# A change to a kernel

A Trainium2 kernel in raw Bass. Each change is traced through the code before it is run; then its result is given, and at the end why.

## The inputs

From the reference program:

~~~python
kernel_name = 'mk_vit_tower_postln_d4_tok_img768_r4_12778d'
~~~

The reference program's inputs, by name, type and shape:

~~~text
x: float32 [16, 3, 128, 128]
L0_tok_W: float32 [192, 768]
L0_attn_Wqkv: float32 [576, 192]
L0_attn_Wproj: float32 [192, 192]
L0_attn_Wv: float32 [16, 256]
L0_attn_bv: float32 [16]
L0_ffn_ln1_w: float32 [192]
L0_ffn_ln1_b: float32 [192]
L0_ffn_ln2_w: float32 [192]
L0_ffn_ln2_b: float32 [192]
L0_ffn_attn_qkv_w: float32 [192, 576]
L0_ffn_attn_qkv_b: float32 [576]
L0_ffn_attn_proj_w: float32 [192, 192]
L0_ffn_attn_proj_b: float32 [192]
L0_ffn_w_g: float32 [192, 8]
L0_ffn_exp_fc_w: float32 [8, 192, 768]
L0_ffn_exp_fc_b: float32 [8, 1, 768]
L0_ffn_exp_proj_w: float32 [8, 768, 192]
L0_ffn_exp_proj_b: float32 [8, 1, 192]
L1_attn_Wq: float32 [192, 192]
L1_attn_bq: float32 [192]
L1_attn_Wk: float32 [192, 192]
L1_attn_bk: float32 [192]
L1_attn_Wv: float32 [192, 192]
L1_attn_bv: float32 [192]
L1_attn_Wo: float32 [192, 192]
L1_attn_bo: float32 [192]
L1_ffn_gate_w: float32 [192, 16]
L1_ffn_gate_b: float32 [16]
L1_ffn_fc1_w: float32 [16, 192, 384]
L1_ffn_fc1_b: float32 [16, 384]
L1_ffn_ln_w: float32 [16, 384]
L1_ffn_ln_b: float32 [16, 384]
L1_ffn_fc2_w: float32 [16, 384, 192]
L1_ffn_fc2_b: float32 [16, 192]
L2_attn_Wqkv: float32 [192, 576]
L2_attn_bqkv: float32 [576]
L2_attn_Wb1: float32 [192, 128]
L2_attn_Wb2: float32 [128, 60]
L2_attn_temperature: float32 [1]
L2_attn_Wproj: float32 [192, 192]
L2_attn_bproj: float32 [192]
L2_attn_ln_w: float32 [192]
L2_attn_ln_b: float32 [192]
L2_attn_mn_w: float32 [16]
L2_attn_mn_b: float32 [16]
L2_ffn_gate_w: float32 [8, 192]
L2_ffn_w13: float32 [8, 1024, 192]
L2_ffn_w2: float32 [8, 192, 512]
L2_ffn_norm_w: float32 [8, 192]
L3_attn_qkv_w: float32 [3, 192, 192]
L3_attn_c_proj_w: float32 [192, 192]
L3_ffn_weight_t: int8 [192, 192]
L3_ffn_bias: float32 [192]
~~~

## The kernel

This version passes the check below. Parts that the changes do not touch are left out, as marked.

~~~python
import math
from contextlib import ExitStack
import numpy as np
import concourse.bass as bass
from concourse import mybir
P = 128
IMAGES, PATCHES = 16, 64
TOKENS = IMAGES * PATCHES
TILES = TOKENS // P
C = 192
KH = C // 2
HEADS, HD = 12, 16
BLOCKS = 3
PAIRS = HEADS // 2
PATCH_IN = 768
KT_PATCH = PATCH_IN // P
BANK = 512
LN_EPS = 1e-5
# ... lines 19 to 48 left out
CAPACITY = TOKENS * 2 * 5 // (4 * 8)
SLOTS = 8 * CAPACITY
ROW_TILES = ((0, P), (P, P), (2 * P, CAPACITY - 2 * P))
CHOICES = 3
# ... lines 53 to 82 left out
def allocate(nc, ctx):
    k = Core()
    k.nc = nc
    def sb(name, shape, dt=F32):
        return ctx.enter_context(nc.sbuf_tensor(name, shape, dt))
    k.S = Signals(nc, ctx)
    k.const = sb("const", [P, CONST_WIDTH])
    k.small = sb("small", [KH + 1, 2, SMALL_WIDTH])
    k.wattn = sb("wattn", [KH + 1, 2, 4 * C])
    k.h = sb("h", [P, TILES, C])
    k.x1 = sb("x1", [P, TILES, C])
    k.ht = sb("ht", [KH + 1, 2, TOKENS])
    k.xs = [sb(f"xs{u}", [P, C]) for u in (0, 1)]
    k.ys = [sb(f"ys{u}", [P, C]) for u in (0, 1)]
    k.ln = {}
    for tag in ("in_", "out_"):
# ... lines 99 to 104 left out
    k.minus_half = sb("minus_half", [P, 2 * HEADS])
    k.ps = ctx.enter_context(nc.psum_tensor("ps", [P, 8, BANK], F32))
    return k
def bank(k, b):
    return k.ps[:, b, :]
def banks(k, b, n):
    return k.ps[:, b:b + n, :].rearrange("p b c -> p (b c)")
def load_constants(nc, k, io):
    S = k.S
    with nc.Block() as block:
# ... lines 115 to 120 left out
        def _(pool):
            nc.gpsimd.memset(k.minus_half[:, :], -0.5)
# ... lines 123 to 126 left out
def embed(nc, k, io):
    S = k.S
    with ExitStack() as own:
        xt = own.enter_context(nc.sbuf_tensor("patches_t", [P, KT_PATCH, TOKENS], F32))
# ... lines 131 to 133 left out
        def _(sp):
            sp.dma_start(w[:, :, :], io["w_embed"]).then_inc(S["w_embed_loaded"], 16)
            for kt in range(0, KT_PATCH, 2):
                sp.dma_start(xt[:, kt, :], io["patches_t"][kt]).then_inc(S[f"patches_loaded{kt}"], 16)
        @block.scalar
        def _(act):
            for kt in range(1, KT_PATCH, 2):
                act.dma_start(xt[:, kt, :], io["patches_t"][kt]).then_inc(S[f"patches_loaded{kt}"], 16)
        @block.tensor
        def _(pe):
            pe.wait_ge(S["w_embed_loaded"], 16)
            for kt in range(KT_PATCH):
                pe.wait_ge(S[f"patches_loaded{kt}"], 16)
                for t in range(TILES):
                    last = nc.tensor.matmul(bank(k, t)[:, 0:C], xt[:, kt, t * P:(t + 1) * P], w[:, kt, :],
                                            start=(kt == 0), stop=(kt == KT_PATCH - 1))
# ... lines 150 to 154 left out
def ln_stats(nc, k, dve, row, tile, tag, eps=LN_EPS):
    S, b = k.S, k.ln[tag]
    nc.vector.bn_stats(b.stats[:, :], row).then_inc(S[tag + "stats_ready"], 1)
    dve.wait_ge(S[tag + "stats_ready"], tile + (S.at(tag + "stats_ready") + 1))
    nc.vector.memset(b.pause[:, :], 0.0)
    nc.vector.bn_aggr(b.meanvar[:, :], b.stats[:, :]).then_inc(S[tag + "meanvar_ready"], 1)
    dve.wait_ge(S[tag + "meanvar_ready"], tile + (S.at(tag + "meanvar_ready") + 1))
    nc.vector.tensor_scalar_add(b.vareps[:, :], b.meanvar[:, 1:2], eps).then_inc(S[tag + "vareps_ready"], 1)
def ln_power(nc, k, pool, tile, tag):
    S, b = k.S, k.ln[tag]
    pool.wait_ge(S[tag + "vareps_ready"], tile + (S.at(tag + "vareps_ready") + 1))
    nc.gpsimd.tensor_tensor(b.rstd[:, :], b.vareps[:, :], k.minus_half[:, 0:1], ALU.pow).then_inc(S[tag + "rstd_ready"], 1)
def ln_apply(nc, k, dve, dst, src, tile, tag):
    S, b = k.S, k.ln[tag]
    dve.wait_ge(S[tag + "rstd_ready"], tile + (S.at(tag + "rstd_ready") + 1))
    return nc.vector.tensor_scalar(dst, src, b.meanvar[:, 0:1], b.rstd[:, :], ALU.subtract, ALU.mult)
LN_SIGNALS = ("stats_ready", "meanvar_ready", "vareps_ready", "rstd_ready")
def tile_of(t, tile):
    return t[:, bass.ds(tile, 1), :].rearrange("p a c -> p (a c)")
def allocate_attention(nc, k, ctx, tag):
    def two(name, shape):
        return [ctx.enter_context(nc.sbuf_tensor(f"{tag}{name}{u}", shape, F32)) for u in (0, 1)]
    a = Core()
    a.xt = two("xt", [KH + 1, 2, P])
    a.qkv = two("qkv", [P, 3, C])
    a.wide = two("wide", [P, 3, HEADS, 2, HD])
    a.qt = two("qt", [P, BLOCKS, P])
    a.kt = two("kt", [P, BLOCKS, 4, PATCHES])
    a.vd = two("vd", [P, PAIRS, 2, 2, HD])
    a.sc = two("sc", [P, HEADS, PATCHES])
    a.pr = two("pr", [P, HEADS, PATCHES])
    a.prt = two("prt", [P, PAIRS, P])
# ... lines 187 to 191 left out
    a.os = two("os", [P, HEADS, HD])
    a.ot = two("ot", [KH + 1, 2, P])
    a.t24 = two("t24", [P, 2 * HEADS])
    a.r24 = two("r24", [P, 2 * HEADS])
    a.tmp = two("tmp", [P, 2, HEADS, HD])
    a.tmp2 = two("tmp2", [P, 2, HEADS, HD])
# ... lines 198 to 201 left out
def clear_attention(nc, k, slots=False):
    a, S = k.a, k.S
    with nc.Block() as block:
# ... lines 205 to 215 left out
        def _(dve):
            for u in (0, 1):
                nc.vector.memset(a.kt[u][:, :, :, :], 0.0)
                nc.vector.memset(a.vd[u][:, :, :, :, :], 0.0)
# ... lines 220 to 232 stand in the diff
    raw = kind == "softmax"
    two = (0, 1)
    score_read = "p_ready" if kind == "linear" else "masked"
# ... lines 236 to 241 stand in the diff
            kft = [own.enter_context(nc.sbuf_tensor(f"kft{u}", [KH, 2, P], F32)) for u in two]
            prod = [own.enter_context(nc.sbuf_tensor(f"prod{u}", [P, HEADS, HD, HD], F32)) for u in two]
        block = own.enter_context(nc.Block())
        def n(name, tile, each=1, more=0):
            return tile * each + (S.at(name) + more + 1)
        @block.sync
        def _(sp):
            sp.dma_start(k.wattn[:, :, :], io["wattn"][layer]).then_inc(S["wattn_loaded"], 16)
            if ahead is not None:
                ahead(sp)
            if kind == "segments":
                sp.dma_start(bil_w[:, :, :], io["bil_w"]).then_inc(S["bil_w_loaded"], 16)
        @block.tensor
        def _(pe):
            pe.wait_ge(S["wattn_loaded"], S.at("wattn_loaded") + 16)
# ... lines 257 to 277 stand in the diff
                    tile = s - 2
                    pe.wait_ge(S[weights_ready], n(weights_ready, tile))
                    if not (isinstance(tile, int) and tile == 0):
                        pe.wait_ge(S["y_ready"], n("y_ready", tile - 1))
                    for p in range(PAIRS):
                        last = nc.tensor.transpose(turned_p[:, p * P:(p + 1) * P],
                                                   a.pr[u][:, 2 * p:2 * p + 2, :].rearrange("p h t -> p (h t)"), ident)
# ... lines 285 to 290 stand in the diff
                        for f in two:
                            out = banks(k, 1, 2)[:, c * 256:c * 256 + C]
                            last = nc.tensor.matmul(out, a.xt[u][0:KH + f, f, :],
                                                    k.wattn[0:KH + f, f, c * C:(c + 1) * C],
                                                    start=(f == 0), stop=(f == 1))
                    last.then_inc(S["qkv_projected"], 1)
                if in_c:
                    pe.wait_ge(S["prt_ready"], n("prt_ready", s - 2))
                    for p in range(PAIRS):
                        last = nc.tensor.matmul(bank(k, 7)[:, p * 64:(p + 1) * 64], a.prt[u][:, p, :],
# ... lines 301 to 312 stand in the diff
                            pe.wait_ge(S["bil_used"], n("bil_used", s, 6, c - 3))
# ... lines 314 to 326 stand in the diff
                    for m in range(BLOCKS):
                        nc.tensor.transpose(bank(k, 0)[:, m * P:(m + 1) * P],
                                            wide[:, 0, m * P:(m + 1) * P], ident)
                    for m in range(BLOCKS):
                        nc.tensor.matmul(bank(k, 1)[:, m * PATCHES:(m + 1) * PATCHES],
                                         wide[:, 1, m * P:(m + 1) * P], const(k, "fold64"),
# ... lines 333 to 358 stand in the diff
                    nc.scalar.activation(a.prt[u][:, :, :].rearrange("p a t -> p (a t)"), turned_p,
                                         ACT.Copy).then_inc(S["prt_ready"], 1)
                if in_a:
                    act.wait_ge(S["qkv_projected"], n("qkv_projected", s))
                    src = k.ps[:, 1:3, :].rearrange("p b (c x) -> p (b c) x", c=2)
                    if raw:
                        for b in two:
                            r = slice(64 * b, 64 * b + 64)
                            last = nc.scalar.activation(a.wide[u][r, :, :, b, :],
                                                        src[r, 0:3, 0:C].rearrange("p c (h d) -> p c h d", d=HD), ACT.Copy)
                        last.then_inc(S["wide_ready"], 1)
                    else:
                        nc.scalar.activation(a.qkv[u][:, :, :], src[:, 0:3, 0:C], ACT.Copy).then_inc(S["qkv_ready"], 1)
                    if kind == "segments":
                        act.wait_ge(S["k_turned"], n("k_turned", s))
                        nc.scalar.activation(kft[u][:, :, :].rearrange("p f t -> p (f t)"), bank(k, 0)[0:KH, 0:2 * P],
                                             ACT.Copy).then_inc(S["kft_ready"], 1)
                    if kind == "linear":
                        act.wait_ge(S["clipped"], n("clipped", s))
                        nc.scalar.activation(a.tmp2[u][:, :, :, :], a.tmp[u][:, :, :, :], ACT.Exp).then_inc(S["elu_exp"], 1)
                if in_b and kind != "linear":
# ... lines 380 to 421 stand in the diff
            heads = [P, HEADS, HD]
            score = scores.rearrange("p (h t) -> p h t", t=PATCHES)
            def input_rows(s, u):
                if pre_ln:
                    ln_stats(nc, k, dve, tile_of(k.h, s), s, "in_")
                    ln_apply(nc, k, dve, k.xs[u][:, :], tile_of(k.h, s), s, "in_").then_inc(S["x_ready"], 1)
                else:
                    nc.vector.tensor_copy(k.xs[u][:, :], tile_of(k.h, s)).then_inc(S["x_ready"], 1)
            def bilinear_values(s, u):
                dve.wait_ge(S["qkv_ready"], n("qkv_ready", s))
                for c in range(6):
                    dve.wait_ge(S["bil_ready"], n("bil_ready", s, 6, c))
                    v0 = a.qkv[u][:, 2, 32 * c:32 * c + 32].rearrange("p (h d) -> p h d", h=2)
                    nc.vector.tensor_tensor(
                        prod[u][:, 2 * c:2 * c + 2, :, :], bank(k, c % 3).rearrange("p (h e j) -> p h e j", h=2, e=HD),
                        bcast(v0.unsqueeze(2), [P, 2, HD, HD]), ALU.mult).then_inc(S["bil_used"], 1)
                dve.wait_ge(S["bil_used"], n("bil_used", s, 6, 5))
                nc.vector.tensor_reduce(a.tmp[u][:, 0, :, :].rearrange("p h e -> p (h e)"),
                                        prod[u][:, :, :, :].rearrange("p h e j -> p (h e) j"),
                                        AX.X, ALU.add).then_inc(S["v_summed"], 1)
                dve.wait_ge(S["v_summed"], n("v_summed", s))
                for b in two:
                    r = slice(64 * b, 64 * b + 64)
                    nc.vector.tensor_tensor(a.wide[u][r, 2, :, b, :], a.tmp[u][r, 0, :, :],
                                            bcast(const(k, "bv")[r, :].unsqueeze(1), [64, HEADS, HD]), ALU.add)
                    last = nc.vector.tensor_copy(a.wide[u][r, 0:2, :, b, :],
                                                 a.qkv[u][r, 0:2, :].rearrange("p c (h d) -> p c h d", d=HD))
                last.then_inc(S["wide_ready"], 1)
            def positive_keys(s, u):
                dve.wait_ge(S["qkv_ready"], n("qkv_ready", s))
                nc.vector.tensor_scalar_min(a.tmp[u][:, :, :, :].rearrange("p c h d -> p (c h d)"),
                                            a.qkv[u][:, 0:2, :].rearrange("p c x -> p (c x)"), 0.0).then_inc(S["clipped"], 1)
                g = tile_of(a.gate1, s)
                for b in two:
# ... lines 456 to 461 stand in the diff
                    for c in two:
                        last = nc.vector.scalar_tensor_tensor(
                            out=a.wide[u][r, c, :, b, :], in0=a.qkv[u][r, c, :].rearrange("p (h d) -> p h d", d=HD),
                            scalar=0.0, in1=a.tmp2[u][r, c, :, :], op0=ALU.max, op1=ALU.add)
                last.then_inc(S["wide_ready"], 1)
            def rotated_keys(s, u):
# ... lines 468 to 474 stand in the diff
                dve.wait_ge(S["square_sums"], n("square_sums", s))
                nc.vector.tensor_scalar(a.t24[u][:, :], a.r24[u][:, :], 1.0 / HD, 1.1920928955078125e-07,
                                        ALU.mult, ALU.add).then_inc(S["ms_ready"], 1)
# ... lines 478 to 483 stand in the diff
                dve.wait_ge(S["normed"], n("normed", s))
                half = [P, 2 * HEADS, HD // 2]
# ... lines 486 to 489 left out
                x4 = a.tmp[u][:, :, :, :].rearrange("p c h (s d) -> p (c h s) d", s=2)
# ... lines 491 to 493 left out
                for b in two:
                    r = slice(64 * b, 64 * b + 64)
                    last = nc.vector.tensor_tensor(a.wide[u][r, 0:2, :, b, :], a.tmp[u][r, :, :, :], a.tmp2[u][r, :, :, :], ALU.add)
                last.then_inc(S["wide_ready"], 1)
            def masked_maximum(s, u):
                dve.wait_ge(S["scored"], n("scored", s))
                if kind in ("softmax", "rotary"):
# ... lines 501 to 504 left out
                if kind == "linear":
                    nc.vector.tensor_tensor(a.pr[u][:, :, :], score, bcast(const(k, "causal01").unsqueeze(1), every),
                                            ALU.mult).then_inc(S["p_ready"], 1)
                if kind == "segments":
# ... lines 509 to 526 left out
            def weights(s, u):
                if kind in ("softmax", "rotary"):
                    dve.wait_ge(S["exped"], n("exped", s))
                    nc.vector.tensor_reduce(a.sum[u][:, :], a.pr[u][:, :, :], AX.X, ALU.add).then_inc(S["sum_ready"], 1)
                    dve.wait_ge(S["sum_ready"], n("sum_ready", s))
                    nc.vector.reciprocal(a.rsum[u][:, :], a.sum[u][:, :]).then_inc(S["rsum_ready"], 1)
                if kind == "linear":
                    dve.wait_ge(S["p_ready"], n("p_ready", s))
                    nc.vector.tensor_reduce(a.sum[u][:, :], a.pr[u][:, :, :], AX.X, ALU.add).then_inc(S["sum_ready"], 1)
                    dve.wait_ge(S["sum_ready"], n("sum_ready", s))
                    nc.vector.tensor_scalar_add(a.max[u][:, :], a.sum[u][:, :], 1e-6).then_inc(S["max_ready"], 1)
                    dve.wait_ge(S["max_ready"], n("max_ready", s))
                    nc.vector.reciprocal(a.rsum[u][:, :], a.max[u][:, :]).then_inc(S["rsum_ready"], 1)
                if kind == "segments":
                    dve.wait_ge(S["exped"], n("exped", s))
                    w4 = a.seg[u][:, :, 0:4].rearrange("p h (s t) -> p h s t", t=2)
                    nc.vector.tensor_tensor(w4, a.segp[u][:, :, 0:4].rearrange("p h (s t) -> p h s t", t=2),
                                            bcast(a.segp[u][:, :, 4:6].unsqueeze(3), [P, HEADS, 2, 2]), ALU.add).then_inc(S["w32"], 1)
                    nc.vector.tensor_tensor(a.sc[u][:, :, :], bcast(const(k, "tail01").unsqueeze(1), every),
                                            bcast(a.segp[u][:, :, 7:8], every), ALU.mult).then_inc(S["tail_ready"], 1)
                    dve.wait_ge(S["w32"], n("w32", s))
                    nc.vector.tensor_tensor(a.seg[u][:, :, 0:4], a.seg[u][:, :, 0:4],
                                            bcast(a.segp[u][:, :, 6:7], [P, HEADS, 4]), ALU.add).then_inc(S["w64"], 1)
                    nc.vector.tensor_reduce(a.sum[u][:, :], a.segp[u][:, :, :], AX.X, ALU.add).then_inc(S["sum_ready"], 1)
                    dve.wait_ge(S["w64"], n("w64", s))
                    dve.wait_ge(S["tail_ready"], n("tail_ready", s))
                    nc.vector.tensor_tensor(a.pr[u][:, :, :].rearrange("p h (s t) -> p h s t", t=SEG),
                                            a.sc[u][:, :, :].rearrange("p h (s t) -> p h s t", t=SEG),
                                            bcast(a.seg[u][:, :, 0:4].unsqueeze(3), [P, HEADS, 4, SEG]),
                                            ALU.add).then_inc(S["p_ready"], 1)
                    dve.wait_ge(S["sum_ready"], n("sum_ready", s))
                    nc.vector.reciprocal(a.rsum[u][:, :], a.sum[u][:, :]).then_inc(S["rsum_ready"], 1)
            def normalised(s, u):
                dve.wait_ge(S["rsum_ready"], n("rsum_ready", s))
                dve.wait_ge(S["mixed"], n("mixed", s))
                o = bank(k, 7)[:, 0:2 * C].rearrange("p (h b d) -> p h b d", b=2, d=HD)
                for b in two:
                    r = slice(64 * b, 64 * b + 64)
                    last = nc.vector.tensor_tensor(a.os[u][r, :, :], o[r, :, b, :],
                                                   bcast(a.rsum[u][r, :].unsqueeze(2), [64, HEADS, HD]), ALU.mult)
                last.then_inc(S["o_scaled" if kind == "linear" else "os_ready"], 1)
                if kind == "linear":
                    dve.wait_ge(S["o_scaled"], n("o_scaled", s))
                    nc.vector.tensor_reduce(a.hs[u][:, :], a.os[u][:, :, :], AX.X, ALU.add).then_inc(S["hsum"], 1)
                    dve.wait_ge(S["hsum"], n("hsum", s))
                    nc.vector.scalar_tensor_tensor(out=a.os[u][:, :, :], in0=a.os[u][:, :, :], scalar=float(HD),
# ... lines 573 to 575 left out
                    nc.vector.tensor_tensor(a.hsq[u][:, :, :], a.os[u][:, :, :], a.os[u][:, :, :],
                                            ALU.mult).then_inc(S["hsquared"], 1)
                    dve.wait_ge(S["hsquared"], n("hsquared", s))
                    nc.vector.tensor_reduce(a.hs[u][:, :], a.hsq[u][:, :, :], AX.X, ALU.add).then_inc(S["hsqsum"], 1)
# ... lines 580 to 585 stand in the diff
                    dve.wait_ge(S["hnormed"], n("hnormed", s))
                    nc.vector.tensor_tensor(a.os[u][:, :, :], a.os[u][:, :, :],
                                            bcast(const(k, "mn_w").unsqueeze(1), heads), ALU.mult).then_inc(S["hweighted"], 1)
# ... lines 589 to 628 stand in the diff
            "projected", "y_ready", "rsum_ready", "sum_ready", "max_ready"]
    both += ["in_" + x for x in LN_SIGNALS if pre_ln] + ["out_" + x for x in LN_SIGNALS if not keep]
    if kind != "softmax":
        both.append("qkv_ready")
    both += ["p_ready"] if kind == "linear" else ["centred", "exped", "masked"]
    if kind == "segments":
        both.append("p_ready")
    S.passed(wattn_loaded=16, **dict.fromkeys(both, TILES))
def turn(nc, k, source, target, kind="raw"):
    S = k.S
    two = (0, 1)
    block_of = k.nc.Block()
    with block_of as block:
        def n(name, i, u):
            return i * 2 + (S.at(name) + u + 1)
        @block.vector
        def _(dve):
            with dve.Fori(0, TILES // 2) as i:
                for u in two:
                    tile = i * 2 + u
                    row = tile_of(source, tile)
                    if kind == "ln2":
                        ln_stats(nc, k, dve, row, tile, "in_")
                        dve.wait_ge(S["x_turned"], n("x_turned", i, u))
                        ln_apply(nc, k, dve, k.xs[u][:, :], row, tile, "in_").then_inc(S["x_ready"], 1)
                        dve.wait_ge(S["x_ready"], n("x_ready", i, u))
                        nc.vector.tensor_copy(tile_of(k.rows, tile), k.xs[u][:, :])
# ... lines 656 to 658 left out
        if kind != "raw":
            @block.gpsimd
            def _(pool):
                with pool.Fori(0, TILES // 2) as i:
                    for u in two:
                        ln_power(nc, k, pool, i * 2 + u, "in_")
        @block.tensor
        def _(pe):
            pe.sem_inc(S["x_turned"], 2)
            with pe.Fori(0, TILES // 2) as i:
                for u in two:
                    pe.wait_ge(S["x_ready"], n("x_ready", i, u))
                    pe.wait_ge(S["turned_free"], n("turned_free", i, u))
                    for f in two:
                        last = nc.tensor.transpose(bank(k, u)[0:KH, f * P:(f + 1) * P],
                                                   k.xs[u][:, f * KH:(f + 1) * KH], const(k, "ident"))
                    last.then_inc(S["x_turned"], 1)
        @block.scalar
        def _(act):
            act.sem_inc(S["turned_free"], 2)
            with act.Fori(0, TILES // 2) as i:
                for u in two:
                    act.wait_ge(S["x_turned"], n("x_turned", i, u + 2))
                    for f in two:
# ... lines 683 to 687 left out
                        else:
                            last = nc.scalar.activation(dst, src, ACT.Copy)
# ... lines 690 to 693 left out
    S, a = k.S, k.a
# ... lines 695 to 753 left out
def route(nc, k, layer, io):
    S = k.S
# ... lines 756 to 759 left out
    with ExitStack() as own:
# ... lines 761 to 772 left out
        place, has_room, slot = [sb(nm, [P, top, TILES]) for nm in ("place", "has_room", "slot")]
# ... lines 774 to 783 left out
        def _(pe):
# ... lines 785 to 801 left out
            nc.tensor.matmul(out, const(k, "earlier"), src[:, 0:width, 0:TILES, :].rearrange("p c t e -> p c (t e)"),
                             start=True, stop=False)
# ... lines 804 to 809 left out
            if layer == 1:
                pe.wait_ge(S["tiles_ready"], 1)
                nc.tensor.matmul(bank(k, 3)[:, 16:16 + E], tiles_row[:, :], const(k, "earlier")[0:E, 0:E],
                                 start=True, stop=True).then_inc(S["started"], 1)
                pe.wait_ge(S["combine_ready"], 1)
                for t in range(TILES):
                    last = nc.tensor.transpose(banks(k, 0, 2)[0:E, t * P:(t + 1) * P], k.combine[:, t, :], const(k, "ident"))
# ... lines 817 to 853 left out
        def _(dve):
# ... lines 855 to 921 left out
            if layer == 1:
# ... lines 923 to 941 left out
                nc.vector.tensor_copy(k.slot[:, :, :], slot[:, :, :]).then_inc(S["slots_ready"], 1)
# ... lines 943 to 960 left out
            else:
# ... lines 962 to 972 left out
                nc.vector.tensor_copy(k.slot[:, 0:2, :], slot[:, 0:2, :]).then_inc(S["slots_ready"], 1)
# ... lines 974 to 983 left out
    S.passed(logits_done=1, route_gap=1, route_exp=1, route_step=route.steps,
             prefix_ready=1, ranked=1, slots_ready=1, rows_sent=16 * top * TILES)
def allocate_experts(nc, k, ctx):
    def sb(name, shape):
        return ctx.enter_context(nc.sbuf_tensor(name, shape, F32))
# ... lines 989 to 995 left out
    k.slot = ctx.enter_context(nc.sbuf_tensor("slot", [P, CHOICES, TILES], U32))
# ... lines 997 to 1011 left out
def sorted_experts(nc, k):
    S = k.S
    H = MOES["l1"]["up"] * P
    N = SORTED
    two = (0, 1)
# ... lines 1017 to 1024 left out
    with ExitStack() as own:
        sb = lambda nm, shape: own.enter_context(nc.sbuf_tensor("sorted_" + nm, shape, F32))
        rows = [sb(f"rows{u}", [P, C]) for u in two]
        xt = [sb(f"xt{u}", [KH + 1, 2, P]) for u in two]
# ... lines 1029 to 1061 left out
        def _(pool):
            def step(s, u, low):
                if low < N:
                    pool.wait_ge(S["tile_vareps"], at(s))
                    nc.gpsimd.tensor_tensor(rstd[u][:, :], vareps[u][:, :], k.minus_half[:, 0:1], ALU.pow).then_inc(S["tile_rstd"], 1)
# ... lines 1067 to 1077 left out
                    last = nc.tensor.transpose(bank(k, u)[0:KH, f * P:(f + 1) * P], rows[u][:, f * KH:(f + 1) * KH], const(k, "ident"))
# ... lines 1079 to 1087 left out
                        last = nc.tensor.transpose(bank(k, 4 + u)[:, m * P:(m + 1) * P], normed[u][:, m * P:(m + 1) * P], const(k, "ident"))
# ... lines 1089 to 1112 left out
        def _(act):
            def take_rows(tile, u, low):
# ... lines 1115 to 1119 left out
                nc.scalar.activation(xt[u][0:KH, :, :].rearrange("p f t -> p (f t)"), bank(k, u)[0:KH, 0:2 * P],
                                     ACT.Copy).then_inc(S["tile_xt"], 1)
            def step(s, u, low):
                if low >= 2:
# ... lines 1124 to 1126 left out
                    nc.scalar.activation(hidt[u][:, :], bank(k, 4 + u)[:, 0:H], ACT.Copy).then_inc(S["tile_hidt"], 1)
# ... lines 1128 to 1137 left out
        def _(dve):
# ... lines 1139 to 1162 left out
            nc.vector.memset(xt[1][KH:KH + 1, :, :], 1.0).then_inc(S["ones_set"], 1)
            in_time(dve, step, 4, N - 2)
def rms_rows(nc, k):
    S = k.S
    with ExitStack() as own:
# ... lines 1168 to 1171 left out
        def _(pool):
            pool.wait_ge(S["rms_sums_ready"], 3)
            nc.gpsimd.tensor_tensor(rstd[:, :], sums[:, :], k.minus_half[:, 0:TILES], ALU.pow).then_inc(S["rms_rstd_ready"], 1)
# ... lines 1175 to 1184 left out
def sent_experts(nc, k, io, layer):
    S = k.S
# ... lines 1187 to 1192 left out
    two = (0, 1)
    with ExitStack() as own:
# ... lines 1195 to 1199 left out
        xt = [sb(f"xt{s}", [KH, 2, CAPACITY]) for s in two]
# ... lines 1201 to 1204 left out
        def n(what, i, s, each=1, j=0, credit=0):
            return i * (2 * each) + (S.at(name(what)) + s * each + j + 1 + credit)
# ... lines 1207 to 1343 left out
def collect(nc, k, choices, shared=False):
    S = k.S
    LATE = 2
    rows = SORTED * P if shared else SLOTS
    with ExitStack() as own:
# ... lines 1349 to 1359 left out
        def _(pool):
            for t in range(TILES + LATE):
# ... lines 1362 to 1365 left out
                if t >= LATE:
                    d = t - LATE
                    pool.wait_ge(S["collect_vareps"], S.at("collect_vareps") + d + 1)
                    nc.gpsimd.tensor_tensor(rstd[:, d:d + 1], vareps[:, d:d + 1], k.minus_half[:, 0:1], ALU.pow).then_inc(S["collect_rstd"], 1)
# ... lines 1370 to 1395 left out
    S.passed(collect_vareps=TILES, collect_rstd=TILES, collect_step=collect.steps,
             **{f"rows_back{t}": 16 * choices for t in range(TILES)})
def quantised(nc, k, io):
    S = k.S
    two = (0, 1)
    with ExitStack() as own:
# ... lines 1402 to 1405 left out
        def n(name, i, u, each=1, j=0):
            return i * (2 * each) + (S.at(name) + u * each + j + 1)
# ... lines 1408 to 1423 left out
        def _(pe):
            with pe.Fori(0, TILES // 2) as i:
# ... lines 1426 to 1431 left out
                for u in two:
# ... lines 1433 to 1435 left out
                    last.then_inc(S["projected"], 1)
        @block.scalar
        def _(act):
            act.wait_ge(S["w_int_loaded"], 16)
            nc.scalar.activation(wb[:, :, :], w_int[:, :, :], ACT.Copy)
            with act.Fori(0, TILES // 2) as i:
                for u in two:
                    act.wait_ge(S["x_turned"], n("x_turned", i, u))
                    nc.scalar.activation(xq[u][:, :, :].rearrange("p f t -> p (f t)"), bank(k, 4 * u)[0:KH, 0:2 * P],
                                         ACT.Copy).then_inc(S["xq_ready"], 1)
        @block.vector
        def _(dve):
            with dve.Fori(0, TILES // 2) as i:
# ... lines 1449 to 1457 left out
                for u in two:
                    dve.wait_ge(S["projected"], n("projected", i, u))
                    nc.vector.scalar_tensor_tensor(out=k.ys[u][:, :], in0=bank(k, 4 * u + 1)[:, 0:C], scalar=float(np.float32(0.02 * 0.01)),
                                                   in1=const(k, "l3_bias"), op0=ALU.mult, op1=ALU.add).then_inc(S["masked"], 1)
                for u in two:
                    dve.wait_ge(S["masked"], n("masked", i, u))
                    nc.vector.tensor_tensor(k.ys[u][:, :], k.ys[u][:, :], tile_of(k.h, i * 2 + u), ALU.add).then_inc(S["y_ready"], 1)
                for u in two:
                    tile = i * 2 + u
                    dve.wait_ge(S["y_ready"], n("y_ready", i, u))
                    ln_stats(nc, k, dve, k.ys[u][:, :], tile, "out_")
                    ln_apply(nc, k, dve, tile_of(k.acc, tile), k.ys[u][:, :], tile, "out_").then_inc(S["result_ready"], 1)
# ... lines 1470 to 1604 left out
~~~

## The check

Each version is built for the chip and then run in the instruction-level simulator with its race detector on. The run must end, and the outputs must be finite and agree with the reference within bounds. A version can fail by a data race, a semaphore race, a deadlock, NaN or inf, wrong values, a read of memory that it has not written, or a refusal by the build. The simulator fills memory that was never written with NaN and refuses most reads of bytes that still belong to an earlier tile.

## Change 1, to the kernel above

~~~diff
--- before.py
+++ after.py
@@ -220,13 +220,15 @@
                 nc.vector.memset(a.xt[u][KH:KH + 1, :, :], 1.0)
                 nc.vector.memset(a.ot[u][KH:KH + 1, :, :], 1.0)
 def in_slots(eng, slot):
-    slot(0, 0, True, False, False)
-    slot(1, 1, True, True, False)
-    with eng.Fori(0, TILES // 2 - 1) as i:
-        slot(i * 2 + 2, 0, True, True, True)
-        slot(i * 2 + 3, 1, True, True, True)
-    slot(TILES, 0, False, True, True)
-    slot(TILES + 1, 1, False, False, True)
+    slot(0, 0, True, False, False, True)
+    slot(1, 1, True, True, False, True)
+    with eng.Fori(0, TILES // 2 - 2) as i:
+        slot(i * 2 + 2, 0, True, True, True, True)
+        slot(i * 2 + 3, 1, True, True, True, True)
+    slot(TILES - 2, 0, True, True, True, True)
+    slot(TILES - 1, 1, True, True, True, False)
+    slot(TILES, 0, False, True, True, False)
+    slot(TILES + 1, 1, False, False, True, False)
 def attention(nc, k, io, layer, kind, pre_ln=None, keep=False, ahead=None):
     S, a = k.S, k.a
     scale = {"softmax": HD ** -0.5, "segments": HD ** -0.5, "rotary": 0.12, "linear": 1.0}[kind]
@@ -236,6 +238,7 @@
     weights_ready = "p_ready" if kind in ("linear", "segments") else "exped"
     scores = banks(k, 3, 2)[:, 0:HEADS * PATCHES]
     turned_p = banks(k, 5, 2)[:, 0:PAIRS * P]
+    turned_x = bank(k, 4)[0:KH, 256:512]
     with ExitStack() as own:
         if kind == "segments":
             bil_w = own.enter_context(nc.sbuf_tensor("bil_w", [KH, PAIRS, 256], F32))
@@ -257,21 +260,24 @@
             if kind == "segments":
                 pe.wait_ge(S["bil_w_loaded"], 16)
             ident = const(k, "ident")
-            def slot(s, u, in_a, in_b, in_c):
-                if in_b:
-                    tile, v = s - 1, 1 - u
-                    pe.wait_ge(S["qk_ready"], n("qk_ready", tile))
-                    if not (isinstance(tile, int) and tile == 0):
-                        pe.wait_ge(S[score_read], n(score_read, tile - 1))
-                    for m in range(BLOCKS):
-                        last = nc.tensor.matmul(scores[:, m * 256:(m + 1) * 256], a.qt[v][:, m, :],
-                                                a.kt[v][:, m, :, :].rearrange("p h t -> p (h t)"),
-                                                start=True, stop=True)
-                    last.then_inc(S["scored"], 1)
+            def turn_out(s, u):
+                pe.wait_ge(S["os_ready"], n("os_ready", s - 2))
+                os = a.os[u][:, :, :].rearrange("p h d -> p (h d)")
+                for f in two:
+                    last = nc.tensor.transpose(bank(k, 5)[0:KH, f * P:(f + 1) * P],
+                                               os[:, f * KH:(f + 1) * KH], ident)
+                last.then_inc(S["o_turned"], 1)
+            def project_out(s, u):
+                pe.wait_ge(S["ot_ready"], n("ot_ready", s - 2))
+                for f in two:
+                    last = nc.tensor.matmul(bank(k, 5)[:, 256:256 + C], a.ot[u][0:KH + f, f, :],
+                                            k.wattn[0:KH + f, f, 3 * C:4 * C], start=(f == 0), stop=(f == 1))
+                last.then_inc(S["projected"], 1)
+            def slot(s, u, in_a, in_b, in_c, in_x):
                 if in_a:
                     pe.wait_ge(S["x_ready"], n("x_ready", s))
                     for f in two:
-                        last = nc.tensor.transpose(bank(k, 0)[0:KH, f * P:(f + 1) * P],
+                        last = nc.tensor.transpose(turned_x[:, f * P:(f + 1) * P],
                                                    k.xs[u][:, f * KH:(f + 1) * KH], ident)
                     last.then_inc(S["x_turned"], 1)
                 if in_c:
@@ -285,6 +291,17 @@
                     last.then_inc(S["p_turned"], 1)
                 if in_a:
                     pe.wait_ge(S["xt_ready"], n("xt_ready", s))
+                if in_b:
+                    tile, v = s - 1, 1 - u
+                    pe.wait_ge(S["qk_ready"], n("qk_ready", tile))
+                    if not (isinstance(tile, int) and tile == 0):
+                        pe.wait_ge(S[score_read], n(score_read, tile - 1))
+                    for m in range(BLOCKS):
+                        last = nc.tensor.matmul(scores[:, m * 256:(m + 1) * 256], a.qt[v][:, m, :],
+                                                a.kt[v][:, m, :, :].rearrange("p h t -> p (h t)"),
+                                                start=True, stop=True)
+                    last.then_inc(S["scored"], 1)
+                if in_a:
                     if not (isinstance(s, int) and s == 0):
                         pe.wait_ge(S["vd_ready"], n("vd_ready", s - 1))
                     for c in range(3):
@@ -301,12 +318,17 @@
                                                 a.vd[u][:, p, :, :, :].rearrange("p a b d -> p (a b d)"),
                                                 start=True, stop=True)
                     last.then_inc(S["mixed"], 1)
+                if in_c and kind not in ("linear", "segments"):
+                    turn_out(s, u)
                 if in_a and kind == "segments":
                     pe.wait_ge(S["qkv_ready"], n("qkv_ready", s))
                     for f in two:
                         last = nc.tensor.transpose(bank(k, 0)[0:KH, f * P:(f + 1) * P],
                                                    a.qkv[u][:, 1, f * KH:(f + 1) * KH], ident)
                     last.then_inc(S["k_turned"], 1)
+                if in_c and kind == "segments":
+                    turn_out(s, u)
+                if in_a and kind == "segments":
                     pe.wait_ge(S["kft_ready"], n("kft_ready", s))
                     for c in range(6):
                         if c >= 3:
@@ -314,13 +336,8 @@
                         nc.tensor.matmul(bank(k, c % 3), kft[u][:, c // 3, :],
                                          bil_w[:, 2 * (c % 3):2 * (c % 3) + 2, :].rearrange("p a b -> p (a b)"),
                                          start=True, stop=True).then_inc(S["bil_ready"], 1)
-                if in_c:
-                    pe.wait_ge(S["os_ready"], n("os_ready", s - 2))
-                    os = a.os[u][:, :, :].rearrange("p h d -> p (h d)")
-                    for f in two:
-                        last = nc.tensor.transpose(bank(k, 5)[0:KH, f * P:(f + 1) * P],
-                                                   os[:, f * KH:(f + 1) * KH], ident)
-                    last.then_inc(S["o_turned"], 1)
+                if in_c and kind != "linear":
+                    project_out(s, u)
                 if in_a:
                     pe.wait_ge(S["wide_ready"], n("wide_ready", s))
                     wide = a.wide[u][:, :, :, :, :].rearrange("p c h b d -> p c (h b d)")
@@ -333,26 +350,31 @@
                                          start=True, stop=True)
                     nc.tensor.matmul(bank(k, 2)[:, 0:2 * C], const(k, "fold128"), wide[:, 2, :],
                                      start=True, stop=True).then_inc(S["folded"], 1)
-                if in_c:
-                    pe.wait_ge(S["ot_ready"], n("ot_ready", s - 2))
-                    for f in two:
-                        last = nc.tensor.matmul(bank(k, 5)[:, 256:256 + C], a.ot[u][0:KH + f, f, :],
-                                                k.wattn[0:KH + f, f, 3 * C:4 * C], start=(f == 0), stop=(f == 1))
-                    last.then_inc(S["projected"], 1)
+                if in_c and kind == "linear":
+                    turn_out(s, u)
+                    project_out(s, u)
             in_slots(pe, slot)
         @block.scalar
         def _(act):
-            def slot(s, u, in_a, in_b, in_c):
+            def take_qk(s, u):
+                act.wait_ge(S["folded"], n("folded", s))
+                nc.scalar.activation(a.qt[u][:, :, :].rearrange("p m t -> p (m t)"), bank(k, 0)[:, 0:3 * P], ACT.Copy)
+                for j in range(4):
+                    r = slice(32 * j, 32 * j + 32)
+                    last = nc.scalar.activation(a.kt[u][r, :, j, :],
+                                                bank(k, 1)[r, 0:BLOCKS * PATCHES].rearrange("p (m t) -> p m t", m=BLOCKS),
+                                                ACT.Copy)
+                last.then_inc(S["qk_ready"], 1)
+            def slot(s, u, in_a, in_b, in_c, in_x):
                 if in_a:
                     act.wait_ge(S["x_turned"], n("x_turned", s))
                     if pre_ln:
                         for f in two:
-                            last = nc.scalar.activation(a.xt[u][0:KH, f, :], bank(k, 0)[0:KH, f * P:(f + 1) * P],
+                            last = nc.scalar.activation(a.xt[u][0:KH, f, :], turned_x[:, f * P:(f + 1) * P],
                                                         ACT.Identity, scale=small(k, pre_ln + "_w")[0:KH, f, :],
                                                         bias=small(k, pre_ln + "_b")[0:KH, f, :])
                     else:
-                        last = nc.scalar.activation(a.xt[u][0:KH, :, :].rearrange("p f t -> p (f t)"),
-                                                    bank(k, 0)[0:KH, 0:2 * P], ACT.Copy)
+                        last = nc.scalar.activation(a.xt[u][0:KH, :, :].rearrange("p f t -> p (f t)"), turned_x, ACT.Copy)
                     last.then_inc(S["xt_ready"], 1)
                 if in_c:
                     act.wait_ge(S["p_turned"], n("p_turned", s - 2))
@@ -380,42 +402,38 @@
                     act.wait_ge(S["centred"], n("centred", s - 1))
                     src, dst = (a.seg, a.segp) if kind == "segments" else (a.sc, a.pr)
                     nc.scalar.activation(dst[1 - u][:, :, :], src[1 - u][:, :, :], ACT.Exp, scale=scale).then_inc(S["exped"], 1)
+                if in_a and kind == "linear":
+                    take_qk(s, u)
                 if in_c:
                     act.wait_ge(S["o_turned"], n("o_turned", s - 2))
                     nc.scalar.activation(a.ot[u][0:KH, :, :].rearrange("p f t -> p (f t)"), bank(k, 5)[0:KH, 0:2 * P],
                                          ACT.Copy).then_inc(S["ot_ready"], 1)
-                if in_a:
-                    act.wait_ge(S["folded"], n("folded", s))
-                    nc.scalar.activation(a.qt[u][:, :, :].rearrange("p m t -> p (m t)"), bank(k, 0)[:, 0:3 * P], ACT.Copy)
-                    for j in range(4):
-                        r = slice(32 * j, 32 * j + 32)
-                        last = nc.scalar.activation(a.kt[u][r, :, j, :],
-                                                    bank(k, 1)[r, 0:BLOCKS * PATCHES].rearrange("p (m t) -> p m t", m=BLOCKS),
-                                                    ACT.Copy)
-                    last.then_inc(S["qk_ready"], 1)
+                if in_a and kind != "linear":
+                    take_qk(s, u)
             in_slots(act, slot)
         @block.gpsimd
         def _(pool):
-            def slot(s, u, in_a, in_b, in_c):
-                if in_a and pre_ln:
-                    ln_power(nc, k, pool, s, "in_")
-                if in_a and kind == "rotary":
-                    pool.wait_ge(S["ms_ready"], n("ms_ready", s))
-                    nc.gpsimd.tensor_tensor(a.r24[u][:, :], a.t24[u][:, :], k.minus_half[:, :], ALU.pow).then_inc(S["rms_ready"], 1)
+            def slot(s, u, in_a, in_b, in_c, in_x):
                 if in_b and kind != "linear":
                     pool.wait_ge(S["max_ready"], n("max_ready", s - 1))
                     t, w = (a.seg, 8) if kind == "segments" else (a.sc, PATCHES)
                     nc.gpsimd.tensor_tensor(t[1 - u][:, :, :], t[1 - u][:, :, :],
                                             bcast(a.max[1 - u][:, :].unsqueeze(2), [P, HEADS, w]),
                                             ALU.subtract).then_inc(S["centred"], 1)
+                if in_a and kind == "rotary":
+                    pool.wait_ge(S["ms_ready"], n("ms_ready", s))
+                    nc.gpsimd.tensor_tensor(a.r24[u][:, :], a.t24[u][:, :], k.minus_half[:, :], ALU.pow).then_inc(S["rms_ready"], 1)
                 if in_c and kind == "linear":
                     pool.wait_ge(S["hvar_ready"], n("hvar_ready", s - 2))
                     nc.gpsimd.tensor_tensor(a.r24[u][:, 0:HEADS], a.t24[u][:, 0:HEADS], k.minus_half[:, 0:HEADS],
                                             ALU.pow).then_inc(S["hrstd_ready"], 1)
+                if in_x and pre_ln:
+                    ln_power(nc, k, pool, s + 1, "in_")
                 if in_c and not keep:
                     ln_power(nc, k, pool, s - 2, "out_")
-            if pre_ln or kind != "linear" or not keep:
-                in_slots(pool, slot)
+            if pre_ln:
+                ln_power(nc, k, pool, 0, "in_")
+            in_slots(pool, slot)
         @block.vector
         def _(dve):
             every = [P, HEADS, PATCHES]
@@ -456,6 +474,7 @@
                     r = slice(64 * b, 64 * b + 64)
                     nc.vector.tensor_tensor(a.wide[u][r, 2, :, b, :], a.qkv[u][r, 2, :].rearrange("p (h d) -> p h d", d=HD),
                                             bcast(g[r, :].unsqueeze(2), [64, HEADS, HD]), ALU.mult)
+            def positive_keys_spread(s, u):
                 dve.wait_ge(S["elu_exp"], n("elu_exp", s))
                 for b in two:
                     r = slice(64 * b, 64 * b + 64)
@@ -468,7 +487,6 @@
                 dve.wait_ge(S["qkv_ready"], n("qkv_ready", s))
                 qk = a.qkv[u][:, 0:2, :].rearrange("p c x -> p (c x)")
                 x = a.tmp[u][:, :, :, :].rearrange("p c h d -> p (c h) d")
-                y = a.tmp2[u][:, :, :, :].rearrange("p c h d -> p (c h) d")
                 nc.vector.tensor_tensor(x.rearrange("p h d -> p (h d)"), qk, qk, ALU.mult).then_inc(S["squared"], 1)
                 dve.wait_ge(S["squared"], n("squared", s))
                 nc.vector.tensor_reduce(a.r24[u][:, :], x, AX.X, ALU.add).then_inc(S["square_sums"], 1)
@@ -478,6 +496,9 @@
                 for b in two:
                     r = slice(64 * b, 64 * b + 64)
                     nc.vector.tensor_copy(a.wide[u][r, 2, :, b, :], a.qkv[u][r, 2, :].rearrange("p (h d) -> p h d", d=HD))
+            def rotated_keys_spread(s, u):
+                x = a.tmp[u][:, :, :, :].rearrange("p c h d -> p (c h) d")
+                y = a.tmp2[u][:, :, :, :].rearrange("p c h d -> p (c h) d")
                 dve.wait_ge(S["rms_ready"], n("rms_ready", s))
                 nc.vector.tensor_tensor(x, a.qkv[u][:, 0:2, :].rearrange("p c (h d) -> p (c h) d", d=HD),
                                         bcast(a.r24[u][:, :].unsqueeze(2), [P, 2 * HEADS, HD]), ALU.mult).then_inc(S["normed"], 1)
@@ -580,6 +601,8 @@
                     dve.wait_ge(S["hsqsum"], n("hsqsum", s))
                     nc.vector.tensor_scalar(a.t24[u][:, 0:HEADS], a.hs[u][:, :], 1.0 / HD, LN_EPS * HD * HD,
                                             ALU.mult, ALU.add).then_inc(S["hvar_ready"], 1)
+            def normalised_heads(s, u):
+                if kind == "linear":
                     dve.wait_ge(S["hrstd_ready"], n("hrstd_ready", s))
                     nc.vector.tensor_tensor(a.os[u][:, :, :], a.os[u][:, :, :],
                                             bcast(a.r24[u][:, 0:HEADS].unsqueeze(2), heads), ALU.mult).then_inc(S["hnormed"], 1)
@@ -589,40 +612,56 @@
                     dve.wait_ge(S["hweighted"], n("hweighted", s))
                     nc.vector.tensor_tensor(a.os[u][:, :, :], a.os[u][:, :, :],
                                             bcast(const(k, "mn_b").unsqueeze(1), heads), ALU.add).then_inc(S["os_ready"], 1)
-            def slot(s, u, in_a, in_b, in_c):
-                if in_a:
-                    input_rows(s, u)
+            def take_values(s, u):
+                dve.wait_ge(S["folded"], n("folded", s))
+                if not (isinstance(s, int) and s < 2):
+                    dve.wait_ge(S["mixed"], n("mixed", s - 2))
+                v = bank(k, 2)[:, 0:2 * C].rearrange("p (a h b d) -> p a h b d", a=PAIRS, h=2, b=2)
+                for h in two:
+                    r = slice(64 * h, 64 * h + 64)
+                    last = nc.vector.tensor_copy(a.vd[u][r, :, h, :, :].rearrange("p a b d -> p a (b d)"),
+                                                 v[r, :, h, :, :].rearrange("p a b d -> p a (b d)"))
+                last.then_inc(S["vd_ready"], 1)
+            def residual(tile, u):
+                dve.wait_ge(S["projected"], n("projected", tile))
+                nc.vector.tensor_tensor(tile_of(k.x1, tile) if keep else k.ys[u][:, :], tile_of(k.h, tile),
+                                        bank(k, 5)[:, 256:256 + C], ALU.add).then_inc(S["y_ready"], 1)
+                if not keep:
+                    dve.wait_ge(S["y_ready"], n("y_ready", tile))
+                    ln_stats(nc, k, dve, k.ys[u][:, :], tile, "out_")
+            def slot(s, u, in_a, in_b, in_c, in_x):
                 if in_b:
                     masked_maximum(s - 1, 1 - u)
-                if in_a and kind == "segments":
-                    bilinear_values(s, u)
+                    if kind == "linear":
+                        weights(s - 1, 1 - u)
                 if in_a and kind == "linear":
                     positive_keys(s, u)
                 if in_a and kind == "rotary":
                     rotated_keys(s, u)
                 if in_c:
                     normalised(s - 2, u)
-                if in_b:
+                if in_a and kind == "segments":
+                    bilinear_values(s, u)
+                if in_a and kind == "linear":
+                    positive_keys_spread(s, u)
+                if in_c:
+                    normalised_heads(s - 2, u)
+                if in_b and kind != "linear":
                     weights(s - 1, 1 - u)
+                if in_x:
+                    input_rows(s + 1, 1 - u)
+                if in_a and kind == "rotary":
+                    rotated_keys_spread(s, u)
+                early = kind != "linear"
+                if in_c and early:
+                    residual(s - 2, u)
                 if in_a:
-                    dve.wait_ge(S["folded"], n("folded", s))
-                    if not (isinstance(s, int) and s < 2):
-                        dve.wait_ge(S["mixed"], n("mixed", s - 2))
-                    v = bank(k, 2)[:, 0:2 * C].rearrange("p (a h b d) -> p a h b d", a=PAIRS, h=2, b=2)
-                    for h in two:
-                        r = slice(64 * h, 64 * h + 64)
-                        last = nc.vector.tensor_copy(a.vd[u][r, :, h, :, :].rearrange("p a b d -> p a (b d)"),
-                                                     v[r, :, h, :, :].rearrange("p a b d -> p a (b d)"))
-                    last.then_inc(S["vd_ready"], 1)
-                if in_c:
-                    tile = s - 2
-                    dve.wait_ge(S["projected"], n("projected", tile))
-                    nc.vector.tensor_tensor(tile_of(k.x1, tile) if keep else k.ys[u][:, :], tile_of(k.h, tile),
-                                            bank(k, 5)[:, 256:256 + C], ALU.add).then_inc(S["y_ready"], 1)
-                    if not keep:
-                        dve.wait_ge(S["y_ready"], n("y_ready", tile))
-                        ln_stats(nc, k, dve, k.ys[u][:, :], tile, "out_")
-                        ln_apply(nc, k, dve, tile_of(k.h, tile), k.ys[u][:, :], tile, "out_")
+                    take_values(s, u)
+                if in_c and not early:
+                    residual(s - 2, u)
+                if in_c and not keep:
+                    ln_apply(nc, k, dve, tile_of(k.h, s - 2), k.ys[u][:, :], s - 2, "out_")
+            input_rows(0, 0)
             in_slots(dve, slot)
     both = ["x_ready", "x_turned", "xt_ready", "qkv_projected", "wide_ready", "folded", "qk_ready", "vd_ready",
             "scored", "p_turned", "prt_ready", "mixed", "os_ready", "o_turned", "ot_ready",
~~~

### Trace

1. The hunks, in order.
- `in_slots`: a sixth flag `in_x`; the loop shrinks to `TILES // 2 - 2` trips, and slots TILES-2 and TILES-1 are peeled.
- `turned_x = bank(k, 4)[0:KH, 256:512]`: the turned input moves from bank 0 to the upper half of bank 4.
- PE: scores move after the x and p transposes and the `xt_ready` wait. `turn_out` and `project_out` use bank 5; `project_out` moves earlier, except for linear, and `turn_out` moves earlier for segments.
- ACT: reads `turned_x`. `take_qk` comes before the ot copy for linear, after it otherwise.
- Pool: `centred` comes first, `ln_power(s + 1)` under `in_x`, tile 0 before the loop, and `in_slots` always runs.
- DVE: keys and heads are split in two, `input_rows(s + 1, 1 - u)` runs ahead, and `residual` precedes `take_values` unless linear.

2. Slot counts. TOKENS = 1024, so TILES = 8. Slots 0 and 1 are followed by i = 0, 1, giving 2, 3, 4, 5, then 6, 7, 8, 9. `in_a` holds in 0..7, `in_b` in 1..8, `in_c` in 2..9 and `in_x` in 0..6. `input_rows(0, 0)` plus seven more gives 8 increments of `x_ready`. `ln_power(…, 0, "in_")` plus seven gives 8 of `in_rstd_ready`. These equal the TILES passed to `S.passed`. In the peeled slots s is the integer 6 or 7; `isinstance(s, int) and s < 2` is false, so `mixed` is still waited for.

3. Bank 4 now holds two things. Scores take columns 0:768 of banks 3 and 4, so m = 2 lands in bank 4 columns 0:256, and `turned_x` takes 256:512. The bytes are disjoint. The Trainium skill's PSUM page says engines collide per bank and quadrant whatever the columns, so every engine pair on bank 4 needs an order.

4. Can PE transpose x(s) while DVE reads scores(s-2)? DVE slot s-1 runs `masked_maximum(s-2)`, then `weights(s-2)`, then `input_rows(s)`, which increments `x_ready`. For non-linear kinds `weights` waits for `exped`, which needs `centred`, which needs `max_ready`. For linear it waits for `p_ready`, carried by the instruction that reads the score. The waits before `x_ready(s)` therefore cover the read. The segments score read falls in omitted lines, but PE's own reuse wait takes `masked` as its end. At s = 1 no scores exist yet. At s = 7, `x_ready(7)` comes from slot 6, after weights(5).

5. Can PE write scores(s-1) while ACT reads turned_x(s)? PE has `pe.wait_ge(S["xt_ready"], n("xt_ready", s))` immediately before the scores, and `xt_ready` sits on the last ACT copy. In slot 8 there is no new x, and xt(7) was waited for in slot 7.

6. ACT against DVE, both reading bank 4: DVE reads scores(s-1) only after `scored(s-1)`, which PE issues after the `xt_ready(s)` wait. ACT reads turned_x(s+1) only after `x_ready(s+1)`, later than that score read by step 4. No overlap remains. The transpose clears written-bits in bank 4, but every score matmul has start=True, stop=True, so no open group is hurt.

7. Bank 0 lost the x transposes; does some write there lose its guard? Fold(s) writes banks 0 to 2. The last reader, take_qk(s-1), ends at `qk_ready(s-1)`, waited for in the in_b part of the same slot. That wait also precedes the qkv matmuls into banks 1 and 2 and the segments k transposes into bank 0. `vd_ready(s-1)` guards bank 2. The bilinear writes follow `qkv_ready` and `kft_ready`, and fold follows `wide_ready`, after all `bil_used`.

8. Bank 5. The p transposes in slot s wait for `y_ready(s-3)`. PE waits for `prt_ready(s-2)` before mixing, so `turn_out` follows ACT's read of turned_p. `project_out` waits for `ot_ready`, and `residual` waits for `projected`. The next PE write to bank 5 is in slot s+1, behind `y_ready(s-2)`. With i = 0 and s = 2 the y wait is for the base value, met at once, and no reader exists. Bank 7: mixing s-2 follows the `os_ready(s-3)` wait of the previous slot's `turn_out`, for every kind.

9. SBUF reuse by running ahead. `input_rows(s + 1, 1 - u)` overwrites xs[1-u], last read by PE for x(s-1). DVE waited in slot s-1 for `folded(s-1)`, later on PE than those transposes. The order is closed by that wait. The single in_ statistics buffers: pool writes rstd for s+1 only after `vareps_ready(s+1)`, behind ln_apply(s) on DVE. vareps is rewritten only after `rstd_ready` was waited for. The out_ apply trails `take_values`, yet the next out_ stats come a slot later. Whether in_ and out_ have separate storage is in omitted lines, though `k.ln[tag]` is indexed per tag.

10. vd in the last slot: mixing tile 7 in slot 9 has no `vd_ready` wait because in_a is false. PE waits there for `y_ready(6)`, which DVE increments in slot 8, after take_values(7) in slot 7. Still covered. vd(6) was waited for in slot 7.

11. Split key routines. Rotary: `rms_ready` precedes the r24 read, and `x` and `y` are both defined in the spread. Apart from Pool's own write of r24[u], which `rms_ready` announces, r24[u] and t24[u] stay untouched between the halves, since the other work uses 1-u or other names. Linear: `elu_exp` precedes the tmp2 read, and the earlier `weights` uses max, sum and rsum of 1-u while `normalised` uses u. `wide_ready` remains on the last write.

12. Deadlock, rotary with pre_ln, middle slot s = 4. PE: x(4), p(2), scores(3), qkv(4), mix(2), then os(2). DVE: max(3), keys(4), normalised(2), exped(3), in_rstd(5), rms(4), projected(2), folded(4). Pool: max(3), ms(4), in_vareps(5), out_vareps(2), the same order as DVE supplies them. ACT: xt(4), prt(2), qkv(4), exp(3), ot(2), qk(4). PE's ot wait needs exp(3), which needs only max(3); fold needs the spread, which precedes `residual`. No cycle.

13. Segments: os(2) is made by `normalised`, before `bilinear_values`, so PE passes `turn_out` before bil_ready. kft(4) precedes exp(3) on ACT. DVE consumes the six products while PE waits for `bil_used`. Linear: PE folds(4) before os(2); DVE reaches heads after the spread; hvar(2) precedes in_vareps(5) on both pool and DVE. ACT takes qk(4), then ot(2), and DVE takes values before `projected`. Softmax: ACT supplies wide itself and nothing crosses.

14. Start: pool runs ln_power(0) as DVE runs input_rows(0), then in_x for tile 1 in slot 0 on both; rotary ms(0) precedes it on both. Operands: transposes output fp32 [96, 128] at partition 0 within one bank, and ACT reads PSUM. Pool touches only SBUF.

15. Weighing. No fault was found in the printed lines. The riskiest new access is the x transpose into bank 4 beside the scores. It is closed on one side by DVE's `exped` or `p_ready` wait before `x_ready`, and on the other by PE's `xt_ready` wait before the scores. Residual risk lies in the omitted masking lines. The forecast is a pass.

Verdict before the run: it passes the check (chance of passing: 88 in 100).

### Result

The version passed the check.

## Why change 1 passed

A near version failed with a data race:

~~~text
PsumBankConflict: PSUM bank conflict (core 0): Activation READ(ps) and the earlier PE WRITE(ps) both use PSUM bank 0, partitions 0-31, and nothing orders them: the earlier instruction is PE instruction #73 and engine Activation is only synchronized with PE instructions through #71.
Prior Instruction I-238 :  PE Matmult out=[dt.float32@ps_set+128:[[4096, 96], [1, 128]]] in=[dt.float32@const_set:[[1181, 128], [1, 128]], dt.float32@xs1_set+96:[[192, 128], [1, 96]]] start_tensor_calc=True stop_tensor_calc=True is_transpose=True tile_size=(128, 128) tile_position=(0, 0)  update:S[x_turned]++1
[cut]
~~~

From that version to this one:

~~~diff
--- before.py
+++ after.py
@@ -239,4 +239,5 @@
     scores = banks(k, 3, 2)[:, 0:HEADS * PATCHES]
     turned_p = banks(k, 5, 2)[:, 0:PAIRS * P]
+    turned_x = bank(k, 4)[0:KH, 256:512]
     with ExitStack() as own:
         if kind == "segments":
@@ -277,5 +278,5 @@
                     pe.wait_ge(S["x_ready"], n("x_ready", s))
                     for f in two:
-                        last = nc.tensor.transpose(bank(k, 0)[0:KH, f * P:(f + 1) * P],
+                        last = nc.tensor.transpose(turned_x[:, f * P:(f + 1) * P],
                                                    k.xs[u][:, f * KH:(f + 1) * KH], ident)
                     last.then_inc(S["x_turned"], 1)
@@ -289,4 +290,6 @@
                                                    a.pr[u][:, 2 * p:2 * p + 2, :].rearrange("p h t -> p (h t)"), ident)
                     last.then_inc(S["p_turned"], 1)
+                if in_a:
+                    pe.wait_ge(S["xt_ready"], n("xt_ready", s))
                 if in_b:
                     tile, v = s - 1, 1 - u
@@ -300,5 +303,4 @@
                     last.then_inc(S["scored"], 1)
                 if in_a:
-                    pe.wait_ge(S["xt_ready"], n("xt_ready", s))
                     if not (isinstance(s, int) and s == 0):
                         pe.wait_ge(S["vd_ready"], n("vd_ready", s - 1))
@@ -369,10 +371,9 @@
                     if pre_ln:
                         for f in two:
-                            last = nc.scalar.activation(a.xt[u][0:KH, f, :], bank(k, 0)[0:KH, f * P:(f + 1) * P],
+                            last = nc.scalar.activation(a.xt[u][0:KH, f, :], turned_x[:, f * P:(f + 1) * P],
                                                         ACT.Identity, scale=small(k, pre_ln + "_w")[0:KH, f, :],
                                                         bias=small(k, pre_ln + "_b")[0:KH, f, :])
                     else:
-                        last = nc.scalar.activation(a.xt[u][0:KH, :, :].rearrange("p f t -> p (f t)"),
-                                                    bank(k, 0)[0:KH, 0:2 * P], ACT.Copy)
+                        last = nc.scalar.activation(a.xt[u][0:KH, :, :].rearrange("p f t -> p (f t)"), turned_x, ACT.Copy)
                     last.then_inc(S["xt_ready"], 1)
                 if in_c:
~~~

PE issues the x transposes before `pe.wait_ge(S["qk_ready"], n("qk_ready", tile))`. In the near version they wrote `bank(k, 0)[0:KH, ...]`, where ACT may still be reading tile 0's fold into `a.qt`. The message shows this write: I-238 reads `xs1` and updates `x_turned`, so it belongs to an odd tile, and its place as PE instruction #73 points to tile 1. The unordered Activation read is likely the `a.qt` copy; the message does not print it. The kernel before the change had the same bank 0 transposes, but the `qk_ready` wait stood ahead of them.

This version writes `turned_x = bank(k, 4)[0:KH, 256:512]`, so the next bank 0 writes follow the `qk_ready` wait. Bank 4 also holds score columns 512:768. Disjoint columns do not help: the Trainium skill's PSUM page says two engines must not use one bank and quadrant at once.

Two waits keep bank 4 ordered. `pe.wait_ge(S["xt_ready"], n("xt_ready", s))` now precedes the score matmuls, so ACT has finished its read. DVE increments `x_ready` for tile s only after `weights(s-2)`, whose `exped` or `p_ready` wait covers the read of scores(s-2). Taking the transposes to bank 4 while leaving the `xt_ready` wait after the scores would lose the first order (not run).

The trace in hindsight. The forecast was right. Steps 3 to 7 decided it: bank 4 was tested for each engine pair, and bank 0 for its `qk_ready` guard. Step 7 asked only about the remaining bank 0 writes and did not say that x transposes left there would have run ahead of `qk_ready`; the near run shows that. Step 4 for the segments score read and step 9 for separate statistics storage rested partly on left-out lines. The pass settles both for the simulator, not for a chip.

To carry over. When PE writes move ahead of a semaphore wait, list every PSUM bank that wait protected. If a write goes to another bank instead, order it against every engine using that bank and quadrant, even at disjoint columns.
